# A separate PE fill plan for the last turn of the attention loop

A Trainium2 kernel in raw Bass, reviewed for correctness before it was run.

## The reference

~~~python
import numpy as np
import jax
import jax.numpy as jnp
def _softmax(x, axis=-1):
    return jax.nn.softmax(x, axis=axis)
def _gelu(x):
    return jax.nn.gelu(x, approximate=True)
def _silu(x):
    return jax.nn.silu(x)
def _sigmoid(x):
    return jax.nn.sigmoid(x)
def _layernorm(x, axis=-1, eps=1e-05):
    m = jnp.mean(x, axis=axis, keepdims=True)
    v = jnp.var(x, axis=axis, keepdims=True)
    return (x - m) / jnp.sqrt(v + eps)
def _scatter_add(tgt, idx, src, axis=0):
    return tgt.at[idx].add(src)
def _segment_sum(src, seg, n):
    return jax.ops.segment_sum(src, seg, n)
kernel_name = 'mk_seq_postln_d1_jaxref_r8_838479'
def setup_inputs(seed: int=0):
    np.random.seed(seed)
    _w = jnp.asarray
    def _L0_attn_setup():
        import jax, jax.numpy as jnp
        import numpy as np
        HIDDEN = 512
        N_HEADS = 32
        KV_HEADS = 8
        HEAD_DIM = 128
        LOW_RANK = 64
        TOP_K_ROPE = 32
        ROPE_THETA = 10000.0
        B, S = (2, 256)
        GROUPS = N_HEADS // KV_HEADS
        _half = HEAD_DIM // 2
        _m = np.ones(_half, dtype=bool)
        _m[:TOP_K_ROPE] = False
        _m = np.concatenate([_m, _m])
        NOPE_MASK = np.tile(_m, KV_HEADS)
        ROPE_IDX = jnp.asarray(np.where(~NOPE_MASK)[0])
        NOPE_IDX = jnp.asarray(np.where(NOPE_MASK)[0])
        R_DIM = int((~NOPE_MASK).sum())
        C_DIM = LOW_RANK * KV_HEADS
        def _rope_tables(seq_len, dtype):
            inv_freq = 1.0 / ROPE_THETA ** (np.arange(0, HEAD_DIM, 2, dtype=np.float32) / HEAD_DIM)
            pos = np.arange(seq_len, dtype=np.float32)
            freqs = np.outer(pos, inv_freq)
            emb = np.concatenate([freqs, freqs], axis=-1)
            return (jnp.asarray(np.cos(emb), dtype), jnp.asarray(np.sin(emb), dtype))
        def _rotate_half(x):
            x1, x2 = (x[..., :HEAD_DIM // 2], x[..., HEAD_DIM // 2:])
            return jnp.concatenate([-x2, x1], axis=-1)
        key = jax.random.key(seed)
        ks = jax.random.split(key, 7)
        s = 0.02
        return {'hidden_states': jax.random.normal(ks[0], (B, S, HIDDEN), jnp.float32), 'Wq': jax.random.normal(ks[1], (N_HEADS * HEAD_DIM, HIDDEN), jnp.float32) * s, 'Wkr': jax.random.normal(ks[2], (R_DIM, HIDDEN), jnp.float32) * s, 'Wdk': jax.random.normal(ks[3], (C_DIM, HIDDEN), jnp.float32) * s, 'Wupk': jax.random.normal(ks[4], (KV_HEADS * HEAD_DIM - R_DIM, C_DIM), jnp.float32) * s, 'Wupv': jax.random.normal(ks[5], (KV_HEADS * HEAD_DIM, C_DIM), jnp.float32) * s, 'Wo': jax.random.normal(ks[6], (HIDDEN, N_HEADS * HEAD_DIM), jnp.float32) * s}
    _L0_attn_in = _L0_attn_setup()
    def _L0_ffn_setup():
        import jax, jax.numpy as jnp
        import numpy as np
        GROUP = 64
        def dequant_q40(w, s, out_features, in_features):
            msb = w >> 4
            lsb = (w & 15 ^ 8) - 8
            g = jnp.concatenate([msb, lsb], axis=1).reshape(-1, GROUP)
            deq = g.astype(s.dtype) * s[:, None]
            return deq.reshape(out_features, in_features)
        key = jax.random.key(seed)
        ks = jax.random.split(key, 7)
        dim, hidden = (512, 1376)
        B, S = (2, 256)
        def packed(k, din, dout):
            return jax.random.randint(k, (din * dout // GROUP // 2, GROUP), -128, 128, dtype=jnp.int32)
        def scales(k, din, dout):
            return (jax.random.uniform(k, (din * dout // GROUP,), dtype=jnp.float32) + 0.5) * 0.01
        x = jax.random.normal(ks[0], (B, S, dim), dtype=jnp.float32)
        w1 = packed(ks[1], dim, hidden)
        s1 = scales(ks[2], dim, hidden)
        w2 = packed(ks[3], hidden, dim)
        s2 = scales(ks[4], hidden, dim)
        w3 = packed(ks[5], dim, hidden)
        s3 = scales(ks[6], dim, hidden)
        return {'x': x, 'w1': w1, 's1': s1, 'w2': w2, 's2': s2, 'w3': w3, 's3': s3}
    _L0_ffn_in = _L0_ffn_setup()
    _d = {'L0_attn_hidden_states': _L0_attn_in['hidden_states'], 'L0_attn_Wq': _L0_attn_in['Wq'], 'L0_attn_Wkr': _L0_attn_in['Wkr'], 'L0_attn_Wdk': _L0_attn_in['Wdk'], 'L0_attn_Wupk': _L0_attn_in['Wupk'], 'L0_attn_Wupv': _L0_attn_in['Wupv'], 'L0_attn_Wo': _L0_attn_in['Wo'], 'L0_ffn_w1': _L0_ffn_in['w1'], 'L0_ffn_s1': _L0_ffn_in['s1'], 'L0_ffn_w2': _L0_ffn_in['w2'], 'L0_ffn_s2': _L0_ffn_in['s2'], 'L0_ffn_w3': _L0_ffn_in['w3'], 'L0_ffn_s3': _L0_ffn_in['s3']}
    _x0 = _d['L0_attn_hidden_states']
    _d['L0_attn_hidden_states'] = jax.random.normal(jax.random.fold_in(jax.random.key(seed), 1), (2, 1024, 512), dtype=_x0.dtype)
    del _x0
    return _d
def reference(L0_attn_hidden_states, L0_attn_Wq, L0_attn_Wkr, L0_attn_Wdk, L0_attn_Wupk, L0_attn_Wupv, L0_attn_Wo, L0_ffn_w1, L0_ffn_s1, L0_ffn_w2, L0_ffn_s2, L0_ffn_w3, L0_ffn_s3):
    def _L0_attn_ref(hidden_states, Wq, Wkr, Wdk, Wupk, Wupv, Wo):
        import jax, jax.numpy as jnp
        import numpy as np
        HIDDEN = 512
        N_HEADS = 32
        KV_HEADS = 8
        HEAD_DIM = 128
        LOW_RANK = 64
        TOP_K_ROPE = 32
        ROPE_THETA = 10000.0
        B, S = (2, 256)
        GROUPS = N_HEADS // KV_HEADS
        _half = HEAD_DIM // 2
        _m = np.ones(_half, dtype=bool)
        _m[:TOP_K_ROPE] = False
        _m = np.concatenate([_m, _m])
        NOPE_MASK = np.tile(_m, KV_HEADS)
        ROPE_IDX = jnp.asarray(np.where(~NOPE_MASK)[0])
        NOPE_IDX = jnp.asarray(np.where(NOPE_MASK)[0])
        R_DIM = int((~NOPE_MASK).sum())
        C_DIM = LOW_RANK * KV_HEADS
        def _rope_tables(seq_len, dtype):
            inv_freq = 1.0 / ROPE_THETA ** (np.arange(0, HEAD_DIM, 2, dtype=np.float32) / HEAD_DIM)
            pos = np.arange(seq_len, dtype=np.float32)
            freqs = np.outer(pos, inv_freq)
            emb = np.concatenate([freqs, freqs], axis=-1)
            return (jnp.asarray(np.cos(emb), dtype), jnp.asarray(np.sin(emb), dtype))
        def _rotate_half(x):
            x1, x2 = (x[..., :HEAD_DIM // 2], x[..., HEAD_DIM // 2:])
            return jnp.concatenate([-x2, x1], axis=-1)
        bsz, q_len, _ = hidden_states.shape
        dt = hidden_states.dtype
        q = (hidden_states @ Wq.T).reshape(bsz, q_len, N_HEADS, HEAD_DIM).transpose(0, 2, 1, 3)
        k_r0 = hidden_states @ Wkr.T
        key_flat = jnp.zeros((bsz, q_len, KV_HEADS * HEAD_DIM), dt).at[..., ROPE_IDX].set(k_r0)
        k = key_flat.reshape(bsz, q_len, KV_HEADS, HEAD_DIM).transpose(0, 2, 1, 3)
        cos, sin = _rope_tables(q_len, dt)
        cos, sin = (cos[None, None], sin[None, None])
        q = q * cos + _rotate_half(q) * sin
        k = k * cos + _rotate_half(k) * sin
        k_r = k.transpose(0, 2, 1, 3).reshape(bsz, q_len, KV_HEADS * HEAD_DIM)[..., ROPE_IDX]
        c_kv = hidden_states @ Wdk.T
        k_c = c_kv @ Wupk.T
        v = (c_kv @ Wupv.T).reshape(bsz, q_len, KV_HEADS, HEAD_DIM).transpose(0, 2, 1, 3)
        key_full = jnp.zeros((bsz, q_len, KV_HEADS * HEAD_DIM), dt).at[..., NOPE_IDX].set(k_c).at[..., ROPE_IDX].set(k_r)
        k = key_full.reshape(bsz, q_len, KV_HEADS, HEAD_DIM).transpose(0, 2, 1, 3)
        k = jnp.repeat(k, GROUPS, axis=1)
        v = jnp.repeat(v, GROUPS, axis=1)
        scale = 1.0 / jnp.sqrt(jnp.asarray(HEAD_DIM, dt))
        scores = jnp.einsum('bhqd,bhkd->bhqk', q, k) * scale
        causal = jnp.tril(jnp.ones((q_len, q_len), bool))
        scores = jnp.where(causal[None, None], scores, jnp.asarray(-1000000000.0, dt))
        attn = jax.nn.softmax(scores, axis=-1)
        out = jnp.einsum('bhqk,bhkd->bhqd', attn, v)
        out = out.transpose(0, 2, 1, 3).reshape(bsz, q_len, N_HEADS * HEAD_DIM)
        return out @ Wo.T
    def _L0_ffn_ref(x, w1, s1, w2, s2, w3, s3):
        import jax, jax.numpy as jnp
        import numpy as np
        GROUP = 64
        def dequant_q40(w, s, out_features, in_features):
            msb = w >> 4
            lsb = (w & 15 ^ 8) - 8
            g = jnp.concatenate([msb, lsb], axis=1).reshape(-1, GROUP)
            deq = g.astype(s.dtype) * s[:, None]
            return deq.reshape(out_features, in_features)
        dim = x.shape[-1]
        hidden = w1.shape[0] * w1.shape[1] * 2 // dim
        W1 = dequant_q40(w1, s1, hidden, dim)
        W3 = dequant_q40(w3, s3, hidden, dim)
        W2 = dequant_q40(w2, s2, dim, hidden)
        a = jnp.einsum('bsd,hd->bsh', x, W1)
        b = jnp.einsum('bsd,hd->bsh', x, W3)
        h = jax.nn.silu(a) * b
        return jnp.einsum('bsh,dh->bsd', h, W2)
    x = L0_attn_hidden_states
    x = _layernorm(x + _L0_attn_ref(x, L0_attn_Wq, L0_attn_Wkr, L0_attn_Wdk, L0_attn_Wupk, L0_attn_Wupv, L0_attn_Wo), axis=-1)
    x = _layernorm(x + _L0_ffn_ref(x, L0_ffn_w1, L0_ffn_s1, L0_ffn_w2, L0_ffn_s2, L0_ffn_w3, L0_ffn_s3), axis=-1)
    return x
_drawn_inputs = setup_inputs
def setup_inputs(seed=0):
    import zlib
    import numpy as np
    out = dict(_drawn_inputs(seed))
    spreads = {}
    factors = {'L0_attn_Wq': 8.0, 'L0_attn_Wkr': 8.0, 'L0_attn_Wupk': 8.0}
    for name, (base, spread) in spreads.items():
        noise = np.random.default_rng([zlib.crc32(name.encode()), seed]).standard_normal(out[name].shape)
        drawn = base * np.exp(spread * noise) if base else spread * noise
        out[name] = jnp.asarray(drawn.astype(out[name].dtype))
    for name, factor in factors.items():
        out[name] = (out[name] * factor).astype(out[name].dtype)
    return out
~~~

## The kernel before

This version passed the check below.

Parts that the change does not touch are left out, as marked.

~~~python
from contextlib import ExitStack
import numpy as np
import concourse.bass as bass
from concourse import mybir
F32 = mybir.dt.float32
F32R = mybir.dt.float32r
BF16 = mybir.dt.bfloat16
I32 = mybir.dt.int32
ALU = mybir.AluOpType
ACT = mybir.ActivationFunctionType
B, S, D = 2, 1024, 512
HEADS, KV, HD = 32, 8, 128
GQ = HEADS // KV
GROUPS = B * KV
C = 512
F = 1376
P = 128
DC = D // P
TB = 512
NBLK = B * S // TB
QT = S // P
FT = (F + P - 1) // P
HI, LO = 0, 1
PASSES = ((HI, HI), (HI, LO), (LO, HI))
SCALE = float(1.0 / np.sqrt(np.float32(HD)))
MASKED = -1.0e30
EPS = 1e-5
CELLS = QT * GQ
LAG = 3
S_RING = 4
PT_UNITS = 4
UNITS = 12
def pieces(c):
    i = c // GQ
    first = c if i < 4 else 16 + 2 * (c - 16)
    out = [(first, 0, min(4, i + 1))]
    if i >= 4:
        out.append((first + 1, 4, i - 3))
    return out
PIECES = 48
def unit_of(i, j0):
    return i if i < 4 else 4 + 2 * (i - 4) + j0 // 4
UNIT_TILE = [0, 1, 2, 3, 4, 4, 5, 5, 6, 6, 7, 7]
FILL = [('pv', 6, -1, 0), ('wo', 5, -1, 1), ('q1', 0, 0, 2), ('pv', 7, -1, 3), ('wo', 6, -1, 5),
        ('wo', 7, -1, 9), ('q1', 1, 0, 0), ('pv', 0, 0, 9), ('q1', 2, 0, 0), ('pv', 1, 0, 8), ('q1', 3, 0, 3),
        ('wo', 0, 0, 14), ('wo', 1, 0, 14), ('pv', 2, 0, 16), ('pv', 3, 0, 20), ('wo', 2, 0, 20),
        ('q0', 0, 1, 20), ('wo', 3, 0, 20), ('q0', 1, 1, 20), ('pv', 4, 0, 22), ('q0', 2, 1, 22),
        ('wo', 4, 0, 21), ('pv', 5, 0, 25), ('q0', 3, 1, 27)]
ROOM = [29, 8, 9, 6, 5, 8, 12, 11, 10, 9, 7, 8, 8, 8, 9, 8, 9, 9, 11, 12, 8, 12, 12, 9, 13, 10, 12, 11, 13, 13,
        11, 7]
V_LATE = 3
FILL_FIRST = [('va', 3, 0, 0), ('va', 4, 0, 0), ('va', 5, 0, 2), ('q1', 0, 0, 4), ('va', 6, 0, 5),
              ('va', 7, 0, 6)] + FILL[6:]
ROOM_FIRST = [12, 8, 7, 7, 7, 7, 7, 7, 7, 4, 3] + ROOM[11:]
def part_of(step):
    return (step >= LAG) + (step >= 16) + (step >= 24)
ACT_ORDER = (("take", 0, "q", "normalise", 1, "exp", "weights"),
             ("take", "q", "normalise", 0, "exp", 1, "weights"),
             ("take", "normalise", 0, "exp", "weights", 1, "q"),
             ("take", "normalise", 0, "exp", "weights", 1, "q"))
DVE_ORDER = (("take", "q", "max", 0, 1),
             ("q", "max", "take", 0, 1),
             ("take", "q", "max", 0, 1),
             ("take", "max", "q", 0, 1))
PE_ORDER = (("scores", "fill", "fill", 0, "fill", 1),
            ("fill", "scores", 0, "fill", "fill", 1),
            ("scores", "fill", 0, "fill", 1, "fill"),
            ("scores", "fill", 0, "fill", 1, "fill"))
SHARES = ((1,), (0, 1), (1, 1.25, 1))
def products(kind, a):
    return 3 * (a + 1) if kind == "pv" else 12
class Plan:
    def __init__(self, fill, room):
        self.fill, self.room = fill, room
        self.bank = self.banks()
        self.spread = self.spread_out()
        self.done_at = {n: s for s in range(CELLS) for n, _a, b in self.spread[s] if b == products(*fill[n][:2])}
    def banks(self):
        here, turn = [], 0
        for kind, a, _g, _s in self.fill:
            here.append(2 + a if kind == "pv" and a < 2 else turn)
            turn ^= here[-1] < 2
        assert turn == 0
        return here
    def bank_done(self, done, n):
        return next((done[m] for m in range(n - 1, -1, -1) if self.bank[m] == self.bank[n]), None)
    def done_of(self, done, kind, a):
        return next((s for n, s in done.items() if self.fill[n][:2] == (kind, a)), None)
    def spread_out(self):
        fill = self.fill
        steps, n, at, done = [[] for _ in range(CELLS)], 0, 0, {}
        for s in range(CELLS):
            room = self.room[s] if s < CELLS - 1 else 10 ** 6
            while n < len(fill) and fill[n][3] <= s and room:
                kind, a, _g, _s = fill[n]
                if at == 0 and (self.bank_done(done, n) == s or kind == "wo" and self.done_of(done, "pv", a) == s):
                    break
                take = min(room, products(kind, a) - at)
                steps[s].append((n, at, at + take))
                room, at = room - take, at + take
                if at == products(kind, a):
                    done[n] = s
                    n, at = n + 1, 0
        assert n == len(fill)
        return steps
LOOP = Plan(FILL, ROOM)
FIRST = Plan(FILL_FIRST, ROOM_FIRST)
DONE_AT = LOOP.done_at
def plan_of(turn):
    return FIRST if turn == "first" else LOOP
def last_jobs(plan):
    return [(plan.bank[n], plan.fill[n][:3], s, plan.fill[n][3]) for n, s in plan.done_at.items() if s >= 12]
assert last_jobs(FIRST) == last_jobs(LOOP) and len(FILL) % 2 == len(FILL_FIRST) % 2 == 0
def cut(parts, weights):
    total, shares = sum(b - a for _n, a, b in parts), []
    ends = [round(total * sum(weights[:k]) / sum(weights)) for k in range(len(weights) + 1)]
    for lo, hi in zip(ends, ends[1:]):
        at, share = 0, []
        for place, a, b in parts:
            x, y = max(lo, at), min(hi, at + b - a)
            if x < y:
                share.append((place, a + x - at, a + y - at))
            at += b - a
        shares.append(share)
    return shares
def valid(n, turn):
    g = plan_of(turn).fill[n][2]
    return {"first": True, "loop": True, "last": g <= 0, "end": g < 0}[turn]
BEFORE = {"first": None, "loop": "loop", "last": "loop", "end": "last"}
def finished(step, turn, ago):
    s, shift = step - ago, 0
    if s < 0:
        turn = BEFORE[turn]
        if turn is None:
            return []
        s, shift = s + CELLS, -1
    if s >= CELLS:
        return []
    plan = plan_of(turn)
    return [(plan.bank[n], plan.fill[n][0], plan.fill[n][1], plan.fill[n][2] + shift)
            for n in sorted(plan.done_at) if plan.done_at[n] == s and valid(n, turn)]
def bank_before(n, turn):
    shift, bank = 0, plan_of(turn).bank[n]
    while True:
        n -= 1
        if n < 0:
            turn = BEFORE[turn]
            if turn is None:
                return None
            n, shift = len(plan_of(turn).fill) - 1, shift - 1
        if plan_of(turn).bank[n] == bank and valid(n, turn):
            return plan_of(turn).fill[n][0], plan_of(turn).fill[n][1], plan_of(turn).fill[n][2] + shift
def program(nc, x, xT, wqT, wkrT, wdkT, wupkT, wupvT, woT, w13p, s13p, w2p, s2p, cosT, sinT, shifts, out):
    xs_d = nc.dram_tensor("xs_d", [NBLK, P, 2, DC, TB], F32).ap()
    k_d = nc.dram_tensor("k_d", [GROUPS // 4, 4, P, 2, S], F32).ap()
    v_d = nc.dram_tensor("v_d", [GROUPS, P, QT, 2, HD], F32).ap()
    y_d = nc.dram_tensor("y_d", [B, QT, P, D], F32).ap()
    x1_d = nc.dram_tensor("x1_d", [NBLK, 4, P, D], F32).ap()
    layer(nc, x, xT, wqT, wkrT, wdkT, wupkT, wupvT, woT, w13p, s13p, w2p, s2p, cosT, sinT, shifts,
          xs_d, k_d, v_d, y_d, x1_d, out)
def words(ap):
    return ap.bitcast(F32)
def three_pass(nc, out, pairs, first=0, end=None):
    every = [(lhsT(a), rhs(b)) for lhsT, rhs in pairs for a, b in PASSES]
    for n in range(first, len(every) if end is None else end):
        ins = nc.tensor.matmul(out, *every[n], start=(n == 0), stop=(n == len(every) - 1))
    return ins
class LayerNorm:
    def __init__(self, nc, at, sem, name, offset, tile):
        self.nc, self.tile = nc, tile
        self.stats = at(offset, f"{name}_stats", [P, 4, 6], F32)
        self.mv = at(offset + 96, f"{name}_mv", [P, 4, 2], F32)
        self.var, self.sd, self.rs, self.tmp = (at(offset + 128 + 32 * k, f"{name}_{n}", [P, 4], F32)
                                                for k, n in enumerate(("var", "sd", "rs", "tmp")))
        self.st, self.link, self.asked, self.sqrt_done, self.done = (
            sem(f"{name}_{n}") for n in ("st", "link", "asked", "sqrt_done", "done"))
    def tile_statistics(self, g, tiles):
        for t in tiles:
            self.nc.vector.bn_stats(self.stats[:, t], self.tile(t)).then_inc(self.st, 1)
    def variance(self, dve, g):
        nc = self.nc
        dve.wait_ge(self.st, 9 * g + 4)
        nc.vector.memset(self.tmp[:], 0.0)
        for t in range(4):
            nc.vector.bn_aggr(self.mv[:, t], self.stats[:, t]).then_inc(self.st, 1)
        dve.wait_ge(self.st, 9 * g + 8)
        nc.vector.tensor_copy(self.var[:], self.mv[:, :, 1]).then_inc(self.st, 1)
        dve.wait_ge(self.st, 9 * g + 9)
        nc.vector.tensor_scalar(self.var[:], self.var[:], EPS, None, ALU.add).then_inc(self.asked, 1)
    def statistics(self, dve, g):
        self.tile_statistics(g, range(4))
        self.variance(dve, g)
    def square_root(self, act, g):
        act.wait_ge(self.asked, g + 1)
        self.nc.scalar.activation(self.sd[:], self.var[:], ACT.Sqrt).then_inc(self.sqrt_done, 1)
    def reciprocal_root(self, dve, g):
        nc, var, sd, rs, tmp = self.nc, self.var[:], self.sd[:], self.rs[:], self.tmp[:]
        dve.wait_ge(self.asked, g + 1)
        dve.wait_ge(self.sqrt_done, g + 1)
        nc.vector.reciprocal(rs, sd).then_inc(self.link, 1)
        dve.wait_ge(self.link, 5 * g + 1)
        nc.vector.tensor_tensor(tmp, rs, rs, ALU.mult).then_inc(self.link, 1)
        dve.wait_ge(self.link, 5 * g + 2)
        nc.vector.tensor_tensor(tmp, tmp, var, ALU.mult).then_inc(self.link, 1)
        dve.wait_ge(self.link, 5 * g + 3)
        nc.vector.tensor_scalar(tmp, tmp, -0.5, 1.5, ALU.mult, ALU.add).then_inc(self.link, 1)
        dve.wait_ge(self.link, 5 * g + 4)
        nc.vector.tensor_tensor(rs, rs, tmp, ALU.mult).then_inc(self.link, 1)
        dve.wait_ge(self.link, 5 * g + 5)
    def scale_tiles(self, tiles):
        for t in tiles:
            self.nc.vector.tensor_scalar(self.tile(t), self.tile(t), self.mv[:, t, 0:1], self.rs[:, t:t + 1],
                                         ALU.subtract, ALU.mult).then_inc(self.done, 1)
    def normalise(self, dve, g):
        self.reciprocal_root(dve, g)
        self.scale_tiles(range(4))
def layer(nc, x, xT, wqT, wkrT, wdkT, wupkT, wupvT, woT, w13p, s13p, w2p, s2p, cosT, sinT, shifts,
          xs_d, k_d, v_d, y_d, x1_d, out):
    with ExitStack() as ctx:
        base = 32 * ((nc.sbuf_base + 31) // 32)
        K = 1024
        def at(offset, name, shape, dt):
            return nc.alloc_sbuf_tensor_at(name, shape, dt, offset=base + offset)
        def sem(name):
            return ctx.enter_context(nc.semaphore(name))
        a_raw = at(0, "a_raw", [P, 2, DC, 512], F32)
        a_xraw = at(16 * K, "a_xraw", [P, DC, TB], F32)
        a_wdk = at(24 * K, "a_wdk", [P, 2, DC, 512], F32R)
        a_wkr = at(40 * K, "a_wkr", [P, 2, DC, 512], F32R)
        a_kf = at(56 * K, "a_kf", [P, 2, TB], F32)
        a_wupk = at(60 * K, "a_wupk", [P, 2, DC, 512], F32R)
        a_ks = at(76 * K, "a_ks", [P, 4, 2, TB], F32R)
        a_xs = at(92 * K, "a_xs", [P, 2, 2, DC, TB], F32R)
        a_rt = at(124 * K, "a_rt", [P, 4, TB], F32)
        a_cosk = at(132 * K, "a_cos", [P, S], F32)
        a_sink = at(136 * K, "a_sin", [P, S], F32)
        a_wupv0 = at(140 * K, "a_wupv0", [P, 2, DC, 512], F32R)
        a_wupv1 = [at(156 * K, "a_wupv1_hi", [P, DC, 512], F32R), at(172 * K, "a_wupv1_lo", [P, DC, 512], F32R)]
        a_vs = at(164 * K, "a_vs", [P, 2, 4, 2, HD], F32R)
        a_cs = at(180 * K, "a_cs", [P, 2, DC, TB], F32R)
        a_later = at(76 * K, "a_later", [P, 2, DC, 512], F32)
        a_zero = at(180 * K, "a_zero", [P, 512], F32)
        kt = at(0, "b_kt", [P, 2, S], F32R)
        vt = at(8 * K, "b_vt", [P, QT, 2, HD], F32R)
        cosq = at(16 * K, "b_cos", [P, S], F32)
        sinq = at(20 * K, "b_sin", [P, S], F32)
        wq = at(24 * K, "b_wq", [P, GQ, 2, DC, HD], F32R)
        sc = at(40 * K, "b_sc", [P, S_RING, S], F32)
        sw = at(56 * K, "b_sw", [P, TB], F32)
        qf = at(58 * K, "b_qf", [P, TB], F32)
        qs = at(60 * K, "b_qs", [P, 2, GQ, 2, TB], F32R)
        xs = at(92 * K, "b_xs", [P, 2, DC, TB], F32R)
        pt = at(108 * K, "b_pt", [P, PT_UNITS, 2, 4, GQ * P], F32R)
        ot = at(172 * K, "b_ot", [P, 2, 2, GQ * P], F32R)
        wo = at(180 * K, "b_wo", [P, GQ, 2, D], F32R)
        wraw = at(196 * K, "b_wraw", [P, 2, 512], F32)
        ys = at(200 * K, "b_ys", [P, 2, D], F32)
        mask = at(204 * K, "b_mask", [P, S], BF16)
        ident = at(206 * K, "b_ident", [P, P], F32)
        spare = at(206 * K + 512, "b_spare", [P, 2], F32)
        a_nop = at(206 * K + 544, "a_nop", [P, 2], F32)
        nmax = at(206 * K + 576, "b_nmax", [P, S_RING], F32)
        rsum = at(206 * K + 608, "b_rsum", [P, S_RING], F32)
        rinv = at(206 * K + 640, "b_rinv", [P, S_RING], F32)
        sps = [ctx.enter_context(nc.psum_tensor(f"b_sps{i}", [P, S], F32)) for i in range(2)]
        tps = [ctx.enter_context(nc.psum_tensor(f"b_tps{i}", [P, 4, P], F32)) for i in range(2)]
        bank = [ctx.enter_context(nc.psum_tensor(f"b_ps{i}", [P, 512], F32)) for i in range(2)]
        a_bank = [sps[0][:, 0:TB], sps[0][:, TB:2 * TB], sps[1][:, 0:TB], sps[1][:, TB:2 * TB],
                  tps[0][:].rearrange("p j q -> p (j q)")]
        a_RING = len(a_bank)
        banks = [bank[0][:], bank[1][:], sps[0][:, TB:2 * TB], sps[1][:, TB:2 * TB]]
        a_first_in = [(sem(f"a_x0_in{k}"), sem(f"a_wdk_in{k}")) for k in range(DC)]
        a_first_hi, a_first_lo = sem("a_first_hi"), sem("a_first_lo")
        a_wkr_in = [sem(f"a_wkr_in{k}") for k in range(DC)]
        a_wkr_hi, a_wkr_lo = sem("a_wkr_hi"), [sem("a_wkr_lo0"), sem("a_wkr_lo1")]
        a_w_in = [sem(f"a_w_in{n}") for n in range(3)]
        a_zeroed = sem("a_zeroed")
        WARM = 12
        a_tab_in, a_x_in = sem("a_tab_in"), sem("a_x_in")
        a_w_hi, a_w_lo, a_wd_lo = sem("a_w_hi"), sem("a_w_lo"), sem("a_wd_lo")
        a_x_hi, a_x_lo = sem("a_x_hi"), sem("a_x_lo")
        a_mm = sem("a_mm")
        a_bank_free = sem("a_bank_free")
        a_part_hi = sem("a_part_hi")
        a_rope_t, a_rope_done = sem("a_rope_t"), sem("a_rope_done")
        a_kr_lo = sem("a_kr_lo")
        a_k_out, a_xs_out, a_y_out = sem("a_k_out"), sem("a_xs_out"), sem("a_y_out")
        a_v_out = [sem("a_v_out0"), sem("a_v_out1")]
        tab_in, masked = sem("b_tab_in"), sem("b_masked")
        k_in, v_in, xs_in = sem("b_k_in"), sem("b_v_in"), sem("b_xs_in")
        w_in = [sem("b_w_in0"), sem("b_w_in1")]
        w_hi, w_lo = sem("b_w_hi"), sem("b_w_lo")
        y_in, y_out = [sem("b_y_in0"), sem("b_y_in1")], [sem("b_y_out0"), sem("b_y_out1")]
        s_done = sem("b_s_done")
        sc_done = sem("b_sc_done")
        exp_done, rinv_done, norm_done = sem("b_exp_done"), sem("b_rinv_done"), sem("b_norm_done")
        t_done = sem("b_t_done")
        pt_hi, pt_lo = sem("b_pt_hi"), sem("b_pt_lo")
        q_mm, q_cos = sem("b_q_mm"), sem("b_q_cos")
        sw_done, sin_done, add_done = sem("b_sw_done"), sem("b_sin_done"), sem("b_add_done")
        q_hi, q_lo = sem("b_q_hi"), sem("b_q_lo")
        pv_done, ot_hi, ot_lo = sem("b_pv_done"), sem("b_ot_hi"), sem("b_ot_lo")
        wo_done, y_added = sem("b_wo_done"), sem("b_y_added")
        SC0, TD0, PTLO0, PV0, WO0, ADD0, QLO0, YO0, WL0 = 2, 8, 2, 4, 8, 1, 1, 1, 2
        a_MM0, a_FREE0, a_KRLO0, a_XLO0, a_OUT0 = 20, a_RING, 2, 1, 1
        LATE = [(wupkT, a_later[:, 0], lambda p: a_wupk[:, p]),
                (wupvT[:, :, 0:512], a_later[:, 1], lambda p: a_wupv0[:, p]),
                (wupvT[:, :, 512:1024], a_raw[:, 0], lambda p: a_wupv1[p][:])]
        CG, RG, NG, VG, GROUPS_A = 0, 4, 8, 12, 20
        END = NBLK - 1
        def a_count(t, g):
            return GROUPS_A * t + g + 1
        LAST = GROUPS - 1
        WPG = 8
        def thru(c):
            return pieces(c)[-1][0] + 1 if c >= 0 else pieces(c + CELLS)[-1][0] + 1 - PIECES
        def cell_at(step, it, turn):
            if step >= 0:
                return (it, step) if turn != "end" and step < CELLS else None
            return (it - 1, step + CELLS) if turn != "first" else None
        def scores_width(i):
            w = P * (i + 1)
# ... lines 323 to 328 left out
        def steps_of(turn):
            return range(CELLS) if turn != "end" else range(max(DONE_AT[n] for n in DONE_AT if FILL[n][2] < 0) + 3)
        def turns(engine, turn_of):
            turn_of(0, "first")
            with engine.Fori(1, LAST) as it:
                turn_of(it, "loop")
            turn_of(LAST, "last")
            turn_of(GROUPS, "end")
        WO_SPLIT = [DONE_AT[next(n for n, f in enumerate(FILL) if f[:2] == ("wo", 7))] + 1 + h for h in range(GQ)]
        WQ_SPLIT = [max(DONE_AT[n] for n, f in enumerate(FILL) if f[:2] == ("q1", 3)) + 1 + h for h in range(GQ)]
        WO_LOADS = [s - 4 for s in WO_SPLIT]
        WQ_LOADS = [max(WO_SPLIT[2 + h % 2] + 1, s - 4) if h < 2 else WQ_SPLIT[h - 2] + 1
# ... lines 341 to 348 left out
        UP_AT = (24, 32, 40, 48, 8, 108, 116, 124, 132, 156, 180)
        DOWN_AT = ((72, 74), (196, 198), (88, 90), (164, 166), (168, 170), (172, 174), (176, 178), (186, 188),
# ... lines 351 to 371 left out
        LOADS = 5
        EARLY = 3
        C_TILES = 4
        WO7 = min(n for n in range(CELLS) if any(LOOP.fill[k][:2] == ("wo", 7) for k, _a, _b in LOOP.spread[n]))
        UPS = [("f", f) for f in range(FT)]
        TURN = [("t", (0, 1)), ("t", (2,)), ("t", (3,))]
        ITEMS = {"first": UPS[:10] + TURN[:1] + UPS[10:] + TURN[1:],
                 "next": UPS[:6] + [i for pair in zip(TURN, UPS[6:9]) for i in pair] + UPS[9:],
                 "last": UPS}
        NORM = {"first": (6, 7, 8), "next": (2, 2, 3), "last": (FT, FT, FT)}
        PER = len(ITEMS["next"])
# ... lines 383 to 401 left out
        def _(sp):
# ... lines 403 to 494 left out
            def turn_of(it, turn):
                for step in steps_of(turn):
# ... lines 497 to 509 left out
                    for _bk, kind, a, g in finished(step, turn, 1):
                        if kind == "q0" and a == 3:
                            sp.wait_ge(q_mm, 8 * (it + g) + 4)
                            load_xs(it + g, 1)
# ... lines 514 to 528 left out
                    if turn != "end" and step in WO_LOADS:
                        load_wo(it, WO_LOADS.index(step))
                    if turn in ("first", "loop") and step in WQ_LOADS:
                        load_wq(it + 1, WQ_LOADS.index(step))
            a_weights()
# ... lines 534 to 564 left out
            load_y(0, 1)
            turn_of(0, "first")
            sp.wait_ge(a_xs_out, 16 * NBLK + a_OUT0)
            sp.wait_ge(a_k_out, 16 * 8 * NBLK + a_OUT0)
# ... lines 569 to 593 left out
        def _(pool):
# ... lines 595 to 628 left out
            def turn_of(it, turn):
                for step in steps_of(turn):
                    for _bk, kind, h, g in finished(step, turn, 2):
                        if kind in ("q0", "q1"):
                            split_q(it + g, int(kind == "q1"), h)
                    for _bk, kind, h, g in finished(step, turn, 1):
                        if kind in ("q0", "q1"):
                            times_sin(it + g, int(kind == "q1"), h)
                    if turn != "end" and step in WO_SPLIT:
                        split_wo(it, WO_SPLIT.index(step))
                    if turn in ("first", "loop") and step in WQ_SPLIT:
                        split_wq(it + 1, WQ_SPLIT.index(step))
            for k in (1, 3):
# ... lines 642 to 662 left out
        def _(act):
# ... lines 664 to 708 left out
            def a_v_hi(t, n, ps):
                act.wait_ge(a_mm, a_count(t, VG + n) + a_MM0)
                act.wait_ge(a_v_out[n % 2], 16 * (4 * t + n // 2) + a_OUT0)
                nc.scalar.activation(a_vs[:, n % 2, :, HI, :], ps.rearrange("p (g d) -> p g d", g=4),
                                     ACT.Copy).then_inc(a_part_hi, 1)
            def a_block_of(t, first):
                a_c_hi(t)
                if first:
                    a_weight_hi(1)
                    a_weight_hi(2)
# ... lines 719 to 775 left out
            def take(bk, kind, it, a):
                if kind in ("q0", "q1"):
                    swap_q(it, int(kind == "q1"), a, bk)
                elif kind == "va":
# ... lines 780 to 818 left out
            def c_block_of(n, place):
                for index, (kind, what) in enumerate(ITEMS[place]):
# ... lines 821 to 823 left out
                    c_hidden(n, index, what)
                    if place == "first" and what + EARLY < FT:
                        c_weights_hi(what + EARLY)
                    if what == 0 and place != "first":
                        norm2.square_root(act, n - 1)
                    if what == NORM[place][1]:
                        norm1.square_root(act, n + 1)
            def turn_of(it, turn):
                for step in steps_of(turn):
                    for job in ACT_ORDER[part_of(step)]:
# ... lines 834 to 842 left out
                        elif job == "q":
                            for _bk, kind, a, g in finished(step, turn, 2):
                                if kind in ("q0", "q1"):
                                    hi_q(it + g, int(kind == "q1"), a)
                        elif job == "weights":
                            if turn != "end" and step in WO_SPLIT:
                                hi_wo(it, WO_SPLIT.index(step))
                            if turn in ("first", "loop") and step in WQ_SPLIT:
                                hi_wq(it + 1, WQ_SPLIT.index(step))
                        elif cell := cell_at(step - LAG, it, turn):
# ... lines 853 to 885 left out
            turns(act, turn_of)
            c_block_of(0, "first")
            with act.Fori(1, END) as n:
                c_block_of(n, "next")
# ... lines 890 to 892 left out
        def _(dve):
# ... lines 894 to 988 left out
            def take(bk, kind, it, a):
                if kind in ("q0", "q1"):
                    cos_q(it, int(kind == "q1"), a, bk)
                elif kind == "va":
# ... lines 993 to 1046 left out
            def c_residual(n, tiles=range(4)):
                for t in tiles:
# ... lines 1049 to 1054 left out
                    nc.vector.tensor_tensor(norm2.tile(t), c_y[t], norm2.tile(t), ALU.add).then_inc(c_z_done, 1)
# ... lines 1056 to 1067 left out
            def c_block_of(n, place):
                for index, (kind, what) in enumerate(ITEMS[place]):
                    if kind == "t":
                        c_transposed_lo(n + 1, place, what)
                        continue
                    ahead = what + EARLY if place == "first" and what + EARLY < FT else None
                    c_gate(n, index, what)
                    if what == 0 and place != "first":
                        c_residual(n - 1)
                    if ahead:
                        c_unpack(ahead, (0,))
                    c_hidden_lo(n, what)
                    if ahead:
                        c_unpack(ahead, (1, 2, 3, 4, 5))
                    if what == 0 and place != "first":
                        c_statistics2(n - 1)
                    if what == 1 and place != "first":
                        norm2.normalise(dve, n - 1)
                    if what == NORM[place][0]:
# ... lines 1087 to 1093 left out
            def turn_of(it, turn):
                for step in steps_of(turn):
# ... lines 1096 to 1098 left out
                    for job in DVE_ORDER[part_of(step)]:
# ... lines 1100 to 1108 left out
                        elif job == "q":
                            for _bk, kind, a, g in finished(step, turn, 2):
                                if kind in ("q0", "q1"):
                                    add_q(it + g, int(kind == "q1"), a)
                        elif cell := cell_at(step - LAG, it, turn):
# ... lines 1114 to 1164 left out
            turns(dve, turn_of)
            c_block_of(0, "first")
            with dve.Fori(1, END) as n:
                c_block_of(n, "next")
# ... lines 1169 to 1172 left out
        def _(pe):
# ... lines 1174 to 1277 left out
            def c_block_of(n, place):
                todo = list(enumerate(ITEMS[place]))[1:]
                for f in range(FT):
                    while todo:
# ... lines 1282 to 1285 left out
                        if todo and todo[0][1] == TURN[2] and f < FT - 1:
                            break
                    if place == "first":
                        c_down(n, f)
                    if f == FT - 1 and place == "first":
                        pe.wait_ge(c_ab_free, PER)
                    if f == FT - 1 and place != "last":
                        c_item(n + 1, 0, "f", 0)
                    if place != "first":
                        c_down(n, f)
            def bank_taken(kind, a, it):
# ... lines 1297 to 1307 left out
            def queries(it, blk, h, bk, a, b):
# ... lines 1309 to 1311 left out
                ins = head_products(h, bk, a, b)
                if b == products("q0", h):
                    ins.then_inc(q_mm, 1)
            def values(it, i, bk, a, b):
# ... lines 1316 to 1395 left out
            for h in range(GQ):
                if h >= 2:
                    pe.wait_ge(q_cos, h - 1)
                queries(0, 0, h, h % 2, 0, products("q0", h))
                if h < V_LATE:
                    a_group(END, VG + h, a_values(h))
# ... lines 1402 to 1404 left out
            pe.wait_ge(y_added, QT * GROUPS)
            c_block_of(0, "first")
            with pe.Fori(1, END) as n:
                c_block_of(n, "next")
            c_block_of(END, "last")
def kernel(L0_attn_hidden_states, L0_attn_Wq, L0_attn_Wkr, L0_attn_Wdk, L0_attn_Wupk, L0_attn_Wupv, L0_attn_Wo,
# ... lines 1411 to 1459 left out
    for name, a in arrays.items():
        a = np.ascontiguousarray(a)
        feeds[f"in_{name}"] = a
        args.append(nc.dram_tensor(f"in_{name}", a.shape, mybir.dt.from_np(a.dtype), kind="ExternalInput").ap())
    args.append(nc.dram_tensor("out", (NBLK, 4, P, D), F32, kind="ExternalOutput").ap())
# ... lines 1465 to 1468 left out
~~~

## The change

The last attention turn has no following group, so the four `q0` jobs of the common plan are empty work there and leave its second half unevenly loaded. The change gives that turn its own `Plan`, built from `FILL` without `q0` and with a flatter `ROOM_LAST` from step 16 on. The remaining PV and output-projection products then spread evenly between the score and transpose work of the late steps. `plan_of` returns the new plan for `"last"`, so every engine derives its takes, banks and waits from the same table.

~~~diff
--- before.py
+++ after.py
@@ -51,8 +51,10 @@
 V_LATE = 3
 FILL_FIRST = [('va', 3, 0, 0), ('va', 4, 0, 0), ('va', 5, 0, 2), ('q1', 0, 0, 4), ('va', 6, 0, 5),
               ('va', 7, 0, 6)] + FILL[6:]
 ROOM_FIRST = [12, 8, 7, 7, 7, 7, 7, 7, 7, 4, 3] + ROOM[11:]
+FILL_LAST = [f for f in FILL if f[0] != "q0"]
+ROOM_LAST = ROOM[:16] + [5, 5, 5, 6, 6, 6, 6, 6, 8, 8, 8, 8, 9, 9, 10, 10]
 def part_of(step):
     return (step >= LAG) + (step >= 16) + (step >= 24)
 ACT_ORDER = (("take", 0, "q", "normalise", 1, "exp", "weights"),
              ("take", "q", "normalise", 0, "exp", 1, "weights"),
@@ -104,11 +106,12 @@
         assert n == len(fill)
         return steps
 LOOP = Plan(FILL, ROOM)
 FIRST = Plan(FILL_FIRST, ROOM_FIRST)
+LAST_TURN = Plan(FILL_LAST, ROOM_LAST)
 DONE_AT = LOOP.done_at
 def plan_of(turn):
-    return FIRST if turn == "first" else LOOP
+    return {"first": FIRST, "last": LAST_TURN}.get(turn, LOOP)
 def last_jobs(plan):
     return [(plan.bank[n], plan.fill[n][:3], s, plan.fill[n][3]) for n, s in plan.done_at.items() if s >= 12]
 assert last_jobs(FIRST) == last_jobs(LOOP) and len(FILL) % 2 == len(FILL_FIRST) % 2 == 0
 def cut(parts, weights):
~~~

## The check

The check is the build for the chip, then a run in the instruction-level simulator with its race detector on. The run must end, and the outputs must be finite and agree with the reference within bounds. The ways it can end:

A. it passes
B. a data race: two accesses to the same memory (SBUF, PSUM or DRAM) that nothing orders, a PSUM bank conflict among them
C. a semaphore race: a wait that different increments can meet, or an increment or clear that is not ordered with a wait and can change what the wait sees
D. deadlock or hang: instructions wait on each other for ever, whether the build finds the cycle, the simulator stops, or the run times out
E. NaN or inf turns up in an output or on the way
F. wrong values: finite, but they differ from the reference by more than the check allows
G. a read of memory that was never written or still holds another tile's data, or an access out of bounds
H. the build refuses the kernel: no space, an operand or instruction that the hardware rules do not allow, or a check of the builder such as low-precision accumulation
I. the chip stops the program with an error

## The review, before the run

Several engine bodies are left out. Where a wait is not shown, the argument rests on the visible tables and semaphore names.

**Plan construction.** Removing `q0` leaves 20 jobs. `banks()` still ends with `turn == 0`: wo3 and wo4 move to bank 0, pv4 stays on bank 1 and pv5 moves to bank 1. `spread_out` places all 20 jobs, so its assert holds. Safe.

**Crossing into "end".** `finished` and `bank_before` go through `BEFORE["end"] = "last"` and `plan_of`. For pv6 in "end" (bank 0), the predecessor is now wo4, done at step 30. For wo5 (bank 1) it is pv5, done at step 31. Both resolve correctly.

**Constants from `DONE_AT`.** `WO_SPLIT` and `steps_of("end")` depend on LOOP jobs finished by step 10. `ROOM_LAST[:16]` equals `ROOM[:16]`, so those steps are unchanged. Safe.

**Accumulation order and numerics.** Each job keeps its products and their order, and pv0 to pv7 stay in sequence. `pv_done` and `wo_done` totals per group are unchanged. Dropping `q0` removes nothing that ran, since `valid` already rejected g=1 in "last".

**The `pt` ring.** This is the doubtful place. It has `PT_UNITS = 4` slots for 12 units per group, so unit u replaces unit u-4. `UNIT_TILE` names the tile whose PV must finish first. ACT and DVE handle pieces for `cell_at(step - LAG, ...)` with `LAG = 3`. PE's matching jobs 0 and 1 are taken to use the same lag.

- Units 6 and 7 (tile 5, cell 20, step 23) replace tiles 2 and 3.
- Units 8 and 9 (tile 6, cell 24, step 27) replace both units of tile 4.
- Units 10 and 11 (tile 7, cell 28, step 31) replace tile 5.

Completion steps by hand:

| job | LOOP | last |
|---|---|---|
| pv2 | 19 | 21 |
| pv3 | 21 | 23 |
| pv4 | 26 | 28 |
| pv5 | 30 | 31 |

LOOP finishes each PV before the step that reuses its slots. The new plan does not.

**pv3 and pv5.** pv3 ends in step 23's fills and pv5 in step 31's. Two `tps` buffers let PE issue that step's two pieces before it needs either back. PE reaches the end of the PV, so these are late but live.

**pv4.** It gets 8 products in step 27 and 7 in step 28.

- In step 27 PE transposes pieces 32 and 33 of cell 24 into the two `tps` buffers.
- Piece 32 goes to unit 8, in the slot holding unit 4. ACT's high half must wait for pv4. DVE's low half must follow ACT.
- Scores for cell 28 can proceed, because they need only the `"max"` of cell 26, which is in DVE's step 26.
- In step 28, `PE_ORDER[3]` is `("scores", "fill", 0, "fill", 1, "fill")`. Weights `(1, 1.25, 1)` cut 7 products at 2 and 5. The first fill takes pv4 to product 10 of 15.
- PE's job 0 is then piece 34, which reuses piece 32's `tps` buffer and needs `pt_lo` for piece 32.

The cycle is: PE at piece 34 waits for DVE's low half of piece 32; DVE waits for ACT's high half; ACT waits for pv4 through `pv_done`; pv4's last five products stand behind piece 34 in PE's in-order stream. No further buffer breaks it.

If the `pt` write had no explicit `pv_done` wait and relied on ACT's earlier `take` of pv4, the same schedule would instead overwrite unit 4 while PE still reads it. The existence of `UNIT_TILE`, an inverse map useful for naming a slot's previous tile, and of `PV0`, an offset for waits reaching back a group, points to an explicit wait.

**Guards.** The visible assert compares `last_jobs` only for FIRST and LOOP. `spread_out` checks bank reuse and wo after pv, but not the `pt` ring.

Least trusted: step 28 of the last turn, pv4 against piece 34.

A 5%, B 9%, C 1%, D 79%, E 1%, F 1%, G 1%, H 3%, I 0%

Forecast: D

## The result

The version deadlocked.

~~~text
DeadlockException: Deadlock detected!
simulate(): machine quiescent with 38 timeline(s) still parked — deadlock:
  core 0 I-1223: parked on SemWait { wait: SyncWait { sync_type: semaphore, id: 187, ant_name: Some("c_w_hi"), wait_mode: sem_ge_imm, wait_value: Some(1), wait_reg: None }, receive_overhead_ns: 35 }
  core 0 I-1225: parked on DeviceAcquire { device: Engine { engine: Pool, component: WAIT_STAGE }, role: OTHER, parts: DeviceParts { mask: 65535, mode: 0 } }
  core 0 I-1227: parked on DeviceAcquire { device: Engine { engine: Pool, component: WAIT_STAGE }, role: OTHER, parts: DeviceParts { mask: 65535, mode: 0 } }
  core 0 I-1229: parked on DeviceAcquire { device: Engine { engine: Pool, component: WAIT_STAGE }, role: OTHER, parts: DeviceParts { mask: 65535, mode: 0 } }
  core 0 I-1231: parked on DeviceAcquire { device: Engine { engine: Pool, component: WAIT_STAGE }, role: OTHER, parts: DeviceParts { mask: 65535, mode: 0 } }
  core 0 I-1233: parked on DeviceAcquire { device: Engine { engine: Pool, component: WAIT_STAGE }, role: OTHER, parts: DeviceParts { mask: 65535, mode: 0 } }
  core 0 I-1235: parked on DeviceAcquire { device: Engine { engine: Pool, component: WAIT_STAGE }, role: OTHER, parts: DeviceParts { mask: 65535, mode: 0 } }
  core 0 I-1237: parked on DeviceAcquire { device: Engine { engine: Pool, component: WAIT_STAGE }, role: OTHER, parts: DeviceParts { mask: 65535, mode: 0 } }
  core 0 I-1239: parked on DeviceAcquire { device: Engine { engine: Pool, component: WAIT_STAGE }, role: OTHER, parts: DeviceParts { mask: 65535, mode: 0 } }
  core 0 I-1247: parked on DeviceAcquire { device: Engine { engine: Pool, component: ISSUE_QUEUE }, role: OTHER, parts: DeviceParts { mask: 65535, mode: 0 } }
  core 0 I-2770: parked on SemWait { wait: SyncWait { sync_type: semaphore, id: 167, ant_name: Some("b_pv_done"), wait_mode: sem_ge_imm, wait_value: Some(129), wait_reg: None }, receive_overhead_ns: 8 }
  core 0 I-2772: parked on DeviceAcquire { device: Engine { engine: Activation, component: WAIT_STAGE }, role: OTHER, parts: DeviceParts { mask: 65535, mode: 0 } }
  core 0 I-2774: parked on DeviceAcquire { device: Engine { engine: Activation, component: WAIT_STAGE }, role: OTHER, parts: DeviceParts { mask: 65535, mode: 0 } }
  core 0 I-4778: parked on SemWait { wait: SyncWait { sync_type: semaphore, id: 158, ant_name: Some("b_pt_hi"), wait_mode: sem_ge_imm, wait_value: Some(753), wait_reg: None }, receive_overhead_ns: 7 }
  core 0 I-4780: parked on DeviceAcquire { device: Engine {
~~~

## The repair

A later version passed the same check. Against the failing version:

~~~diff
--- before.py
+++ after.py
@@ -46,20 +46,20 @@
         ('wo', 0, 0, 14), ('wo', 1, 0, 14), ('pv', 2, 0, 16), ('pv', 3, 0, 20), ('wo', 2, 0, 20),
         ('q0', 0, 1, 20), ('wo', 3, 0, 20), ('q0', 1, 1, 20), ('pv', 4, 0, 22), ('q0', 2, 1, 22),
         ('wo', 4, 0, 21), ('pv', 5, 0, 25), ('q0', 3, 1, 27)]
 ROOM = [29, 8, 9, 6, 5, 8, 12, 11, 10, 9, 7, 8, 8, 8, 9, 8, 9, 9, 11, 12, 8, 12, 12, 9, 13, 10, 12, 11, 13, 13,
         11, 7]
 V_LATE = 3
 FILL_FIRST = [('va', 3, 0, 0), ('va', 4, 0, 0), ('va', 5, 0, 2), ('q1', 0, 0, 4), ('va', 6, 0, 5),
               ('va', 7, 0, 6)] + FILL[6:]
 ROOM_FIRST = [12, 8, 7, 7, 7, 7, 7, 7, 7, 4, 3] + ROOM[11:]
-FILL_LAST = [f for f in FILL if f[0] != "q0"]
-ROOM_LAST = ROOM[:16] + [5, 5, 5, 6, 6, 6, 6, 6, 8, 8, 8, 8, 9, 9, 10, 10]
+FILL_LAST = FILL[:16] + [FILL[19], FILL[17], FILL[22], FILL[21]]
+ROOM_LAST = ROOM[:16] + [6, 6, 6, 6, 7, 7, 7, 6, 7, 7, 7, 7, 7, 8, 8, 12]
 def part_of(step):
     return (step >= LAG) + (step >= 16) + (step >= 24)
 ACT_ORDER = (("take", 0, "q", "normalise", 1, "exp", "weights"),
              ("take", "q", "normalise", 0, "exp", 1, "weights"),
              ("take", "normalise", 0, "exp", "weights", 1, "q"),
              ("take", "normalise", 0, "exp", "weights", 1, "q"))
 DVE_ORDER = (("take", "q", "max", 0, 1),
              ("q", "max", "take", 0, 1),
              ("take", "q", "max", 0, 1),
~~~

## Why

**The lines.** `FILL_LAST = [f for f in FILL if f[0] != "q0"]` keeps `pv` 4 behind `wo` 3. The low values of `ROOM_LAST` from step 16 on then slow everything before it. By hand through `spread_out`, the end of the last turn runs as follows.

| version | pv2 done | pv3 done | pv4 done | pv5 done |
|---|---|---|---|---|
| `LOOP`, used for this turn before | 19 | 21 | 26 | 30 |
| failing plan | 21 | 23 | 28 | 31 |
| repair | 21 | 22 | 26 | 30 |

In the failing plan pv4 gets 8 products in step 27 and its last 7 in step 28.

**Why step 27 matters.** With `LAG = 3`, step 27 handles cell 24, pieces 32 and 33. Piece 32 belongs to unit 8. With `PT_UNITS = 4` its slot still holds unit 4, and `UNIT_TILE[4]` is tile 4. The slot is free only when pv4 is done.

**The tool's numbers.**
- An Activation instruction waits for `b_pv_done` at 129. Less `PV0` = 4 this is 125 = 8·15 + 5, which is pv4 of group 15.
- Another instruction waits for `b_pt_hi` at 753 = 48·15 + 33, which is piece 32 of group 15. It fits the low-half write on the Vector engine.
- Both are immediates with no register, as suits `turn_of(LAST, "last")`, which stands outside the `Fori`.

**The cycle, in code order.** In step 28 the PE runs `("scores", "fill", 0, "fill", 1, "fill")`. Seven products cut by `(1, 1.25, 1)` fall as 2, 3 and 2, so pv4 stands at 10 of 15 when job 0 comes up.

Job 0 is piece 34, and the five missing products stand after it. Piece 34 takes the `tps` buffer of piece 32, so it needs that piece's low half. The low half waits for the high half (753). The high half waits for pv4 (129). pv4 waits behind piece 34. The Pool instruction parked on `c_w_hi` is most likely a bystander, since the visible `c_weights_hi` calls on ACT come after `turns(act, turn_of)`.

**The repair.** The new `FILL_LAST` takes `FILL[19]` (pv4) before `FILL[17]` (wo3), and `FILL[22]` (pv5) before `FILL[21]` (wo4). The new `ROOM_LAST` reshapes the late steps. pv4 then ends in step 26, before piece 32 needs its slot, and pv5 in step 30, before step 31 reuses tile 5's slots. The diff edits the two plan tables and no wait statement, so this is a cure of the schedule and silences nothing.

By hand, not run:
- The new order with the old `ROOM_LAST` ends pv4 in step 27, in the fill between jobs 0 and 1, which breaks this cycle.
- The new `ROOM_LAST` with the old order still ends pv4 in step 28, with 12 of 15 done before job 0.

By this count the reorder is what removes this cycle, and the new room values add a step of margin. Moving pv5 ahead of wo4 is not needed for the cycle reported.

**Not settled.** The tool text is cut off before any line that names the PE, and no engine is printed for the instruction at 753, so the PE's wait on the `tps` buffer is inferred. The PE body and the use of `SHARES` are left out. The split of the two repaired lines was not run separately.

## On a chip

The program should hang on a chip too, because the cycle lies in the kernel's own waits and the in-order streams, not in a rule of the checker. The Trainium skill ("TensorE: Matmul & The Clock Gate") has matmuls start and complete in program order, so pv4's products cannot pass piece 34, and "Debugging Trainium Hangs" lists waits that can never be met as a cause of hangs. No chip run is shown.

## The review in hindsight

The review forecast D and named the place that failed. The deciding step was to lay pv4's completion at step 28 beside the reuse of unit 4's slot at step 27. It then cut step 28's seven products at 2 and 5, which left five products behind piece 34 in the PE's stream.

The tool's values match this exactly: 129 is pv4 and 753 is piece 32, both of group 15. The review also separated the late cases that it judged live, pv3 and pv5, from the fatal one by asking whether two `tps` buffers carry the PE to the end of the PV. The run passed pv3's late step, since it reached piece 32. It never reached pv5's.

The `pv_done` wait and the PE's lag were inferred from left-out code and marked as such. The run confirms the wait. There is no real flaw to name.

## What to carry to other kernels

When a schedule table is retuned for one trip of a loop, recompute when each job ends and compare it with every ring slot that job frees, not only with the dependencies that the table builder checks. A consumer that ends late is harmless only if the engine that runs it can reach its end before it needs back a buffer held by the waiting chain. Look inside the step, at the order of fills and other jobs, because here five products on the wrong side of one transpose made the difference. Jobs that do not run in that trip may still have fixed the order and timing of those that do.
